# A change to a kernel

A Trainium2 kernel in Tile for eight cores. Each change is traced through the code before it is run; then its result is given, and at the end why.

## The inputs

From the reference program:

~~~python
kernel_name = 'mk_conv_preact_d2_conv_nchw128_r2_6216d5'
~~~

The reference program's inputs, by name, type and shape, before any split over the cores:

~~~text
x: bfloat16 [2, 64, 128, 128]
L0_conv_e0b0c1: bfloat16 [64, 64, 3, 3]
L0_conv_e0b0c2: bfloat16 [64, 64, 3, 3]
L0_conv_e0b1c1: bfloat16 [64, 64, 3, 3]
L0_conv_e0b1c2: bfloat16 [64, 64, 3, 3]
L0_conv_e1b0c1: bfloat16 [64, 64, 3, 3]
L0_conv_e1b0c2: bfloat16 [64, 64, 3, 3]
L0_conv_e1b0ds: bfloat16 [64, 64, 1, 1]
L0_conv_e1b1c1: bfloat16 [64, 64, 3, 3]
L0_conv_e1b1c2: bfloat16 [64, 64, 3, 3]
L0_conv_e2b0c1: bfloat16 [64, 64, 3, 3]
L0_conv_e2b0c2: bfloat16 [64, 64, 3, 3]
L0_conv_e2b0ds: bfloat16 [64, 64, 1, 1]
L0_conv_e2b1c1: bfloat16 [64, 64, 3, 3]
L0_conv_e2b1c2: bfloat16 [64, 64, 3, 3]
L0_conv_dec0w: bfloat16 [64, 64, 2, 2]
L0_conv_dec1w: bfloat16 [64, 64, 2, 2]
L1_conv_w_off: bfloat16 [18, 64, 3, 3]
L1_conv_b_off: bfloat16 [18]
L1_conv_w_def: bfloat16 [64, 64, 3, 3]
~~~

## The kernel

This version passes the check below. Parts that the changes do not touch are left out, as marked.

~~~python
from contextlib import ExitStack
import numpy as np
import concourse.bass as bass
import concourse.tile as tile
from concourse import dve_ops, mybir
from concourse.masks import make_identity
from concourse.replica_groups import get_cc_xor_peer_info
F32 = mybir.dt.float32
BF = mybir.dt.bfloat16
I32 = mybir.dt.int32
U32 = mybir.dt.uint32
AF = mybir.ActivationFunctionType
ALU = mybir.AluOpType
PS = bass.MemoryType.PSUM
BN = float(1.0 / np.sqrt(1.0 + 0.001))
BN2 = BN * BN
BIG = 3.0e38
GROUPS = [list(range(8))]
PAD = 136
RNE = 12582912.0
AHEAD = 7
POOLW = 320
SV = (4, 8, 10, 13, 16)
NPE = 2
S1 = ["e0b0c1", "e0b0c2", "e0b1c1", "e0b1c2", "e1b0c2", "e1b1c1", "e1b1c2", "e2b0c2", "e2b1c1", "e2b1c2"]
S2 = ["e1b0c1", "e2b0c1"]
WPAIRS = [("e0b0c1", "e0b0c2"), ("e0b1c1", "e0b1c2"), ("e1b0c1", "e2b0c1"),
          ("e1b0c2", "e1b1c1"), ("e1b1c2", "e2b0c2"), ("e2b1c1", "e2b1c2")]
def input_shard_spec():
    return {"x": ("core_a", None, None, None)}
def kernel(tc, ins, outs):
    ET = mybir.EngineType
    with tc.manual_schedule(engines={ET.PE, ET.Activation, ET.DVE, ET.Pool, ET.SP}), ExitStack() as keep:
        _body(tc, ins, outs, keep)
def _body(tc, ins, outs, keep):
    nc = tc.nc
    x, out = ins["x"], outs[0]
    W = lambda n: ins["L0_conv_" + n]
    V, A, P, T = nc.vector, nc.scalar, nc.gpsimd, nc.tensor
# ... lines 40 to 45 left out
    pT = conv_ps.enter_context(tc.tile_pool(name="psT", bufs=3, space=PS))
    pC = conv_ps.enter_context(tc.tile_pool(name="psC", bufs=4, space=PS))
    pM = conv_ps.enter_context(tc.tile_pool(name="psM", bufs=1, space=PS))
    xr = ap.tile([128, 20, 128], BF, name="xr")
    x2f = ap.tile([128, 16, 128], BF, name="x2f")
    wn = {}
    def load_pair(a, b, eng):
        t = cp.tile([128, 576], BF, name="wn_" + a)
        eng.dma_start(out=t[0:64, :], in_=W(a).rearrange("o i a b -> o (i a b)"))
        eng.dma_start(out=t[64:128, :], in_=W(b).rearrange("o i a b -> o (i a b)"))
        wn[a] = t
# ... lines 57 to 61 left out
    def rows_of(start, n):
        return x[0, :, bass.ds(start, n), :].rearrange("c (i p) w -> p c i w", p=2)
# ... lines 64 to 75 left out
    wds = cp.tile([128, 64], BF, name="wds")
    nc.sync.dma_start(out=wds[0:64, :], in_=W("e1b0ds").rearrange("o i a b -> o (i a b)"))
    nc.sync.dma_start(out=wds[64:128, :], in_=W("e2b0ds").rearrange("o i a b -> o (i a b)"))
    wdec = cp.tile([128, 2, 256], BF, name="wdec")
# ... lines 80 to 82 left out
    wdefn = cp.tile([64, 576], BF, name="wdefn")
    nc.sync.dma_start(out=wdefn[:], in_=ins["L1_conv_w_def"].rearrange("o i a b -> o (i a b)"))
    woffn = cp.tile([32, 576], BF, name="woffn")
    nc.sync.dma_start(out=woffn[0:18, :], in_=ins["L1_conv_w_off"].rearrange("o i a b -> o (i a b)"))
    Lb = kp.tile([128, 64], BF, name="Lb")
    bo = ins["L1_conv_b_off"].rearrange("(k t) -> t k", t=2)
    ident = kp.tile([128, 128], BF, name="ident")
    mav = cp.tile([128, 128], F32, name="mav")
    mav2 = cp.tile([128, 128], F32, name="mav2")
    smat = cp.tile([32, 2, 32, 2], F32, name="smat")
    L1 = cp.tile([128, 10, 2, 3, 128], BF, name="L1")
    L2 = cp.tile([128, 2, 3, 3, 128], BF, name="L2")
    Loff = kp.tile([128, 2, 3, 64], BF, name="Loff")
    Lds = cp.tile([128, 2, 2, 128], BF, name="Lds")
    Ldec = cp.tile([128, 2, 2, 2, 128], BF, name="Ldec")
    Wp = kp.tile([128, 4, 64], BF, name="Wp")
    W8 = kp.tile([128, 2, 64], BF, name="W8")
    def zero(t, eng=P):
        n = len(t.shape)
        letters = "abcdef"[:n - 1]
        fl = t.rearrange("p %s -> p (%s)" % (" ".join(letters), " ".join(letters))) if n > 2 else t
        eng.memset(fl.bitcast(F32), 0.0)
    def act_tile(n, w, name, pool=ap):
        t = pool.tile([128, n, w + 2], BF, name=name)
        P.memset(t[:, :, 0:w + 2:w + 1], 0.0)
        return t
    epst = cp.tile([128, 1], F32, name="epst")
    warm = cp.tile([128, 1], F32, name="warm")
# ... lines 111 to 115 left out
    P.affine_select(out=smat[:], in_=smat[:], pattern=[[0, 2], [1, 32], [0, 2]],
                    compare_op=ALU.is_equal, fill=0.0, base=0, channel_multiplier=-1)
    X0 = act_tile(20, 128, "X0")
    H1 = act_tile(19, 128, "H1")
# ... lines 120 to 122 left out
    oh = cp.tile([128, 8], F32, name="oh")
    V.memset(oh[:], 0.0)
    V.memset(oh[:, bass.ds(pid_v, 1)], 1.0)
    mk = cp.tile([128, 4], F32, name="mk")
    tmpm = cp.tile([128, 2], F32, name="tmpm")
    V.tensor_add(out=tmpm[:, 0:1], in0=oh[:, 0:1], in1=oh[:, 4:5])
    V.tensor_add(out=tmpm[:, 1:2], in0=oh[:, 3:4], in1=oh[:, 7:8])
    V.memset(mk[:], 1.0)
    for c0, src in ((0, 0), (2, 1)):
        V.tensor_scalar(out=mk[:, c0:c0 + 1], in0=tmpm[:, src:src + 1], scalar1=-1.0, scalar2=1.0, op0=ALU.mult, op1=ALU.add)
    V.tensor_copy(out=mk[0:64, 1:2], in_=mk[0:64, 0:1])
    V.tensor_copy(out=mk[64:128, 3:4], in_=mk[64:128, 2:3])
    mkc = {}
    for nm, v in (("bn", BN), ("bn2", BN2), ("bn5", BN * BN2 * BN2), ("big", BIG)):
        t = cp.tile([128, 4], F32, name="mk_" + nm)
        V.tensor_scalar(out=t[:], in0=mk[:], scalar1=v, scalar2=None, op0=ALU.mult)
        mkc[nm] = t
    lowm = kp.tile([128, 1], F32, name="lowm")
    V.reduce_sum(out=lowm[:], in_=ident[:].rearrange("p (h j) -> p h j", h=2)[:, :, 18:36], axis=mybir.AxisListType.XY)
    V.tensor_scalar(out=lowm[:], in0=lowm[:], scalar1=-1.0, scalar2=None, op0=ALU.mult)
    p16 = kp.tile([128, 8], F32, name="p16")
    m16 = kp.tile([128, 16], F32, name="m16")
    m8 = kp.tile([128, 8], F32, name="m8")
# ... lines 146 to 150 left out
    def ev(e, o, i):
        if e is A:
            A.activation(o, i, AF.Copy)
        else:
            V.tensor_copy(out=o, in_=i)
    def transposed(w, np_, typ):
        ps = pT.tile([128, 3, 128], BF, name="pst")
        v = w[0:np_, :].rearrange("p (i t) -> p t i", t=9)
        for kx in range(3):
            for h in range(2):
                ky = (typ + h) % 3
                T.transpose(ps[h * 64:h * 64 + 64, kx, 0:np_], v[:, ky * 3 + kx, :], ident[0:np_, 0:np_])
        return ps
    J = lambda v: v.rearrange("p k (j o) -> p j k o", j=2)
    def prep_parts(pair):
        a = pair[0]
        t = wn[a]
        if a in S1:
            i0 = S1.index(a)
            js = slice(i0, i0 + 2)
            def f0(e):
                ev(e, lv1[:, js, 0, :, 0, :], J(transposed(t, 128, 0)[:]))
            def f1(e):
                ev(e, lv1[:, js, 1, :, 1, :], J(transposed(t, 128, 1)[:]))
            def f2(e):
                p2 = transposed(t, 128, 2)
                ev(e, lv1[0:64, js, 1, :, 0, :], J(p2[0:64]))
                ev(e, lv1[64:128, js, 0, :, 1, :], J(p2[64:128]))
            return [f0, f1, f2]
        def g1(e):
            p1 = transposed(t, 128, 1)
            ev(e, lv2[:, :, 1, :, 0, :], J(p1[:]))
            ev(e, lv2[:, :, 2, :, 1, :], J(p1[:]))
        def g2(e):
            p2 = transposed(t, 128, 2)
            ev(e, lv2[64:128, :, 0, :, 0, :], J(p2[64:128]))
            ev(e, lv2[64:128, :, 1, :, 1, :], J(p2[64:128]))
        return [g1, g2]
    def prep_ds(e):
        pd = pT.tile([128, 3, 128], BF, name="pst")
        T.transpose(pd[0:64, 0, :], wds[:], ident[:])
        for n in range(2):
            for r in range(2):
                ev(e, Lds[0:64, n, r, r * 64:(r + 1) * 64], pd[0:64, 0, n * 64:(n + 1) * 64])
    def prep_def(e):
        pdf = pT.tile([128, 9, 64], BF, name="pst")
# ... lines 197 to 200 left out
        for h in range(2):
            hp = slice(h * 64, h * 64 + 64)
            for o, i in ((Wp[hp], pdf[hp, h:8:2, :]), (W8[hp, h, :], pdf[hp, 8, :])):
                if e is A:
# ... lines 205 to 207 left out
    def prep_off(typ):
        def f(e):
            p = transposed(woffn, 18, typ)
            for rows, a, rout in {0: [(slice(0, 128), 0, 0)], 1: [(slice(0, 128), 1, 1)],
                                  2: [(slice(0, 64), 1, 0), (slice(64, 128), 0, 1)]}[typ]:
                sv_ = p[rows, :, 0:18].rearrange("p x (k t) -> p x t k", t=2)
                for set_ in range(3):
                    ev(e, Loff[rows, a, :, set_ * 18 + rout * 9:set_ * 18 + rout * 9 + 9], sv_[:, :, 1 if set_ < 2 else 0, :])
        return f
    def keep_warm(n):
        pw = pC.tile([128, 512], F32, name="pc")
        for _ in range(n):
            T.matmul(pw[:], L1[:, 0, 0, 0, :], L1[:, 0:2].rearrange("p n a k m -> p (n a k m)")[:, 0:512], start=True, stop=True)
    pm = pM.tile([128, 128], F32, name="pm")
    sm2 = smat[:].rearrange("g a b c -> g (a b c)")
    T.matmul(pm[:], sm2, sm2, start=True, stop=True)
    A.activation(mav[:], pm[:], AF.Copy, scale=1.0 / 16)
    A.activation(mav2[:], pm[:], AF.Copy, scale=1.0 / 32768)
# ... lines 226 to 229 left out
    def to_e2(mv, name):
        V.scalar_tensor_tensor(out=mv[:, 1:2], in0=mv[:, 0:1], scalar=mv[:, 0:1], in1=mv[:, 1:2], op0=ALU.mult, op1=ALU.add)
    img = T.snap((T.partition_id() // 4) * 4, min_val=0, max_val=4)
    def group_stats(slots, n, avg, name):
        pm_ = pM.tile([128, 128], F32, name="pm")
        T.matmul(pm_[:, 0:8 * n].rearrange("p (a b) -> p a b", a=4), avg[:], slots[:, bass.ds(img, 4), :], start=True, stop=True)
        g = cp.tile([128, 4], F32, name=name)
        V.reduce_sum(out=g[:, 0:2], in_=pm_[:, 0:8 * n].rearrange("p (a b n) -> p b a n", b=2, n=n), axis=mybir.AxisListType.XY)
        V.scalar_tensor_tensor(out=g[:, 2:3], in0=g[:, 0:1], scalar=g[:, 0:1], in1=g[:, 1:2], op0=ALU.mult, op1=ALU.subtract)
        V.tensor_scalar(out=g[:, 2:3], in0=g[:, 2:3], scalar1=0.0, scalar2=None, op0=ALU.min)
        A.activation(g[:, 3:4], g[:, 2:3], AF.Sqrt, bias=epst[:], scale=-1.0)
        V.reciprocal(out=g[:, 1:2], in_=g[:, 3:4])
        return g[:, 0:1], g[:, 1:2]
    st = cp.tile([128, 4, 6], F32, name="st")
    for q in range(4):
        V.bn_stats(out=st[:, q, :], in_=xr[:, 2 + 4 * q:6 + 4 * q, :].rearrange("p a b -> p (a b)"))
    mv1 = cp.tile([128, 2], F32, name="mv1")
    V.bn_aggr(out=mv1[:], in_=st[:].rearrange("p a b -> p (a b)"))
    to_e2(mv1, "sq1")
    mva = cp.tile([128, 8, 2], F32, name="mva")
# ... lines 250 to 262 left out
    rm = cp.tile([128, 2], F32, name="rm")
# ... lines 264 to 269 left out
    code = kp.tile([128, 384], F32, name="code")
    iox = kp.tile([128, 128], BF, name="iox")
    pair2 = kp.tile([128, 64], BF, name="pair2")
    pcol = kp.tile([128, 9], F32, name="pcol")
    dyf = kp.tile([128, 384], BF, name="dyf")
    zrow = kp.tile([128, 64], BF, name="zrow")
    s16 = kp.tile([8, 2, 8, 8], F32, name="s16")
    ones = kp.tile([128, 128], F32, name="ones")
    def far_constants():
        ci = cp.tile([128, 384], I32, name="codei")
        P.iota(ci[:], pattern=[[1, 384]], base=1, channel_multiplier=384)
        P.tensor_copy(out=code[:], in_=ci[:])
        xi2 = cp.tile([128, 128], I32, name="xi2")
        P.iota(xi2[:], pattern=[[1, 128]], base=0, channel_multiplier=0)
        P.tensor_copy(out=iox[:], in_=xi2[:])
        P.tensor_tensor(out=pair2[:], in0=ident[:, 0:64], in1=ident[:, 64:128], op=ALU.add)
# ... lines 286 to 289 left out
        def pstt(out, in0, scalar, in1, op0, op1):
            t = cp.tile([128, in0.free_size()], F32, name="pt%d" % len(pts))
            pts.append(t)
            P.tensor_scalar(out=t[:], in0=in0, scalar1=scalar, scalar2=None, op0=op0)
            P.tensor_tensor(out=out, in0=t[:], in1=in1, op=op1)
# ... lines 295 to 306 left out
        dcon = cp.tile([128, 9, 24], F32, name="dcon")
        dcb = cp.tile([128, 9, 24], BF, name="dcb")
        tab = cp.tile([128, 2, 72], F32, name="dtabc")
        P.memset(dcon[:], 0.0)
        ip = cp.tile([128, 9], I32, name="ip")
        P.iota(ip[:], pattern=[[2, 9]], base=2, channel_multiplier=0)
        ipf = cp.tile([128, 9], F32, name="ipf")
        P.tensor_copy(out=ipf[:], in_=ip[:])
        off = cp.tile([128, 1], F32, name="roff")
# ... lines 316 to 320 left out
        for a in (0, 4):
            P.memset(tab[:, 1, a:a + 28:9], 1.0)
            P.memset(tab[:, 0, 4 + a:4 + a + 28:9], 1.0)
        yv = lambda par, i, p0: tab[:, par, 36:72].rearrange("p (a b) -> p a b", b=4)[:, p0:p0 + 7:2, i:i + 1]
        for par, i, p0 in ((1, 0, 0), (1, 2, 1), (0, 1, 1), (0, 3, 2)):
            P.memset(yv(par, i, p0), 1.0)
        dif = cp.tile([128, 72], F32, name="dtabd")
        P.tensor_sub(out=dif[:], in0=tab[:, 1], in1=tab[:, 0])
# ... lines 329 to 342 left out
    def halo_bufs(buf, w, name):
        own_n = buf.shape[1] - 7
        src = ap.tile([128, 10, 4, w], BF, name=name + "s")
        dst = ap.tile([128, 10, 4, w], BF, name=name + "d")
        zero(src[:])
        for e in (0, 9):
            zero(dst[:, e])
        return buf, w, own_n, src, dst
    halo0 = halo_bufs(F0, 128, "hx0")
    oas = [kp.tile([128, 8, 512], BF, name="oa%d" % i) for i in range(4)]
    fla = kp.tile([128, 8, 1], F32, name="fla")
    for n in range(2):
        for rin in range(2):
            h = slice(rin * 64, rin * 64 + 64)
            for l in range(2):
                P.tensor_copy(out=Ldec[h, n, rin, l, :].rearrange("p (k o) -> p k o", k=2),
# ... lines 359 to 363 left out
    D0 = ap.tile([128, 8, 64], BF, name="D0")
    rt = kp.tile([128, 9, 128], BF, name="rt")
    rtab = nc.dram_tensor("rtab", [2, 192, 408], BF)
    dtab = nc.dram_tensor("dtab", [131, 39, 64], BF)
    xg = nc.dram_tensor("xg", [128, 8, 2048], BF)
    xp = nc.dram_tensor("xp", [128, PAD + 128 + PAD, 64], BF)
    wd = nc.dram_tensor("wd", [4, 9, 2, 2, 256], BF)
    XT = kp.tile([128, 40, 64], BF, name="XT")
    DT = kp.tile([128, 40, 64], BF, name="DT")
    D2T = kp.tile([128, 40, 64], BF, name="D2T")
    hs = ap.tile([128, 10, 256], BF, name="hs")
    hd = ap.tile([128, 10, 256], BF, name="hd")
# ... lines 376 to 382 left out
    kxi = cp.tile([65, 12, 3], I32, name="kxi")
    P.iota(kxi[64:65], pattern=[[0, 12], [1, 3]], base=-1, channel_multiplier=0)
    P.tensor_copy(out=Lb[64:65, 0:36], in_=kxi[64:65].rearrange("p a b -> p (a b)"))
    xo = kp.tile([128, 3, 128], BF, name="xo")
# ... lines 387 to 389 left out
    xi = cp.tile([33, 3, 128], I32, name="xi")
    P.iota(xi[32:33], pattern=[[0, 3], [1, 128]], base=0, channel_multiplier=0)
    P.tensor_copy(out=xo[32:33], in_=xi[32:33])
    negqi = cp.tile([128, 1], I32, name="negqi")
    P.iota(negqi[:], pattern=[[0, 1]], base=0, channel_multiplier=-1)
    negq = kp.tile([128, 1], F32, name="negq")
    P.tensor_copy(out=negq[:], in_=negqi[:])
    sv = cp.tile([128, 2, 18], F32, name="sv")
    for h in range(2):
        P.tensor_tensor(out=sv[:, h], in0=ident[:, h * 64:h * 64 + 18], in1=ident[:, h * 64 + 18:h * 64 + 36], op=ALU.add)
    sel = kp.tile([128, 2, 18, 64], BF, name="sel")
    P.tensor_copy(out=sel[:], in_=sv[:].unsqueeze(3).to_broadcast([128, 2, 18, 64]))
    selw = kp.tile([128, 2, 18, 64], BF, name="selw")
# ... lines 403 to 406 left out
    def conv(groups, w, mms, ev_fn, fe=0):
        for i, n in groups:
            ps = pC.tile([128, 512], F32, name="pc")
            pv = ps[:, 0:n * w].rearrange("p (a b) -> p a b", a=n)
            lst = mms(i, n)
            for j, (l, r) in enumerate(lst):
                T.matmul(pv, l, r, start=(j == 0), stop=(j == len(lst) - 1))
            ev_fn(i, n, pv)
            for _ in range(fe):
                fill.pop(0)(V)
    def split(n, g):
        return [(i, min(g, n - i)) for i in range(0, n, g)]
    def mm_s1(ci, src, w):
        return lambda i, n: [(L1[:, ci, a, kx, :], src[:, i + a:i + a + n, kx:kx + w]) for a in range(2) for kx in range(3)]
    def ev_relu(dst, w, scale, masks, off=0):
        key = {BN: "bn", BN2: "bn2", BN * BN2 * BN2: "bn5"}[scale]
        def f(i0, n, pv):
            j = 0
            while j < n:
                if i0 + j in masks:
                    m = masks[i0 + j]
                    A.activation(dst[:, off + i0 + j, 1:w + 1], pv[:, j, :], AF.Relu, scale=mkc[key][:, m:m + 1])
                    j += 1
                    continue
                k = j
                while k < n and i0 + k not in masks:
                    k += 1
                A.activation(dst[:, off + i0 + j:off + i0 + k, 1:w + 1], pv[:, j:k, :], AF.Relu, scale=scale)
                j = k
        return f
    def ev_res(dst, w, res, roff, masks, off=0):
        def f(i0, n, pv):
            j = 0
            while j < n:
# ... lines 441 to 445 left out
                else:
                    while k < n and i0 + k not in masks:
                        k += 1
                V.custom_op(dve_ops.TENSOR_ADD_SAT, out=dst[:, off + i0 + j:off + i0 + k, 1:w + 1], in0=pv[:, j:k, :],
                                    in1=res[:, i0 + j + roff:i0 + k + roff, 1:w + 1], s0=s0, s1=0.0)
                j = k
        return f
    def halo_send(h):
        buf, w, own_n, src, dst = h
        V.tensor_copy(out=src[:, bass.ds(pid_v + 2, 1), :, :], in_=buf[:, own_n:own_n + 4, 1:w + 1].unsqueeze(1))
        V.tensor_copy(out=src[:, bass.ds(pid_v, 1), 0:3, :], in_=buf[:, 4:7, 1:w + 1].unsqueeze(1))
        sf = src[:].rearrange("p a b c -> p a (b c)")
        df = dst[:].rearrange("p a b c -> p a (b c)")
        with tc.collective(replica_groups=GROUPS, shared_outs=[df[:, 1:9]], sems=1) as cc:
            (recv,) = cc.sems
            inc = cc.remote_dma_broadcast_einops(df[:, 1:9], sf[:, 1:9], remote_sem=recv, rearrange="R p S f -> S p R f")
            cc.wait_inc(recv, inc, acquire=[df[:, 1:9]])
    def halo_recv(h):
        buf, w, own_n, src, dst = h
        V.tensor_scalar(out=buf[:, 0:4, 1:w + 1].unsqueeze(1), in0=dst[:, bass.ds(pid_v, 1), :, :], scalar1=mk[:, 0:1], scalar2=None, op0=ALU.mult)
        A.activation(buf[:, own_n + 4:own_n + 7, 1:w + 1].unsqueeze(1), dst[:, bass.ds(pid_a + 2, 1), 0:3, :], AF.Copy, scale=mk[:, 2:3])
    s1i = S1.index
    conv(split(19, 4), 128, mm_s1(s1i("e0b0c1"), X0, 128), ev_relu(H1, 128, BN2, {0: 0, 1: 1, 17: 3, 18: 2}))
# ... lines 469 to 474 left out
    conv([(4, 4), (8, 4)], 128, *c4)
    for t in oas[0:2]:
        zero(t[:])
    fill.pop(0)(A)
    fill.pop(0)(A)
    def x2f_part(q):
        V.scalar_tensor_tensor(out=x2f[:, 4 * q:4 * q + 4, :], in0=F0[:, 4 * q + 4:4 * q + 8, 1:129], scalar=BN, in1=xr[:, 4 * q + 2:4 * q + 6, :], op0=ALU.mult, op1=ALU.add)
    def level(net, src, bufs, w, names, ns, halo, fe_in, fe_edge, side):
        hb, y1, h2, o = bufs
        n0, n1, n2, n3 = ns
        def mm_s2(i, n):
            return [(L2[:, net, a, kx, :], src[:, 2 * i + a:2 * i + a + 2 * n - 1:2, kx:kx + 2 * w:2]) for a in range(3) for kx in range(3)]
        def mm_c2(i, n):
            l = mm_s1(s1i(names[0]), hb, w)(i, n)
            for r in range(2):
                l.append((Lds[:, net, r, :], src[:, 2 * i + 2 + r:2 * i + 2 + r + 2 * n - 1:2, 1:1 + 2 * w:2]))
            return l
        stages = (
            (n0, mm_s2, ev_relu(hb, w, BN, {0: 0, 1: 1, n0 - 2: 3, n0 - 1: 2})),
            (n1, mm_c2, ev_relu(y1, w, BN if net == 0 else BN * BN2 * BN2, {0: 0, n1 - 1: 2})),
            (n2, mm_s1(s1i(names[1]), y1, w), ev_relu(h2, w, BN2, {0: 1, n2 - 1: 3})),
            (n3, mm_s1(s1i(names[2]), h2, w), ev_res(o, w, y1, 1, {}, off=(4 if net == 0 else 0))),
        )
        for i, (n, mm, ev_) in enumerate(stages):
            if i == halo_at[net]:
                halo_recv(halo)
            if n > 4:
                conv([(2, n - 4)], w, mm, ev_, fe=fe_in[i])
        if halo_at[net] == 4:
            halo_recv(halo)
        for i, (n, mm, ev_) in enumerate(stages):
            conv([(0, 2), (n - 2, 2)], w, mm, ev_)
            for _ in range(fe_edge[i]):
                fill.pop(0)(V)
            for g in side[i]:
                g()
    halo_at = (2, 4)
    xs = [(lambda q=q: x2f_part(q)) for q in range(4)]
    level(0, F0, E1, 64, ("e1b0c2", "e1b1c1", "e1b1c2"), (11, 10, 9, 8), halo0, (1, 1, 1, 1), (0, 0, 0, 0), (xs[0:1], xs[1:2], xs[2:3], []))
    fill.pop(0)(A)
    F1 = E1[3]
    halo_send(halo1)
    for t in oas[2:4]:
        zero(t[:])
    f1s = ap.tile([128, 8, 64], F32, name="f1s")
    V.tensor_scalar(out=f1s[:], in0=F1[:, 4:12, 1:65], scalar1=BN * BN2, scalar2=None, op0=ALU.mult)
    level(1, F1, E2, 32, ("e2b0c2", "e2b1c1", "e2b1c2"), (7, 6, 5, 4), halo1, (1, 1, 0, 0), (0, 0, 0, 0), (xs[3:4], [], [], []))
    Q = E2[3]
    pd0 = pC.tile([128, 512], F32, name="pc")
    pv = pd0[:].rearrange("p (j r w l) -> p r l j w", j=4, r=2, w=32)
    for j, (r, l) in enumerate(((0, 0), (0, 1), (1, 0), (1, 1))):
        T.matmul(pv[:, r, l], Ldec[:, 0, r, l, :], Q[:, :, 1:33], start=(j == 0), stop=(j == 3), skip_group_check=True)
    for h in range(2):
        V.scalar_tensor_tensor(out=D0[:, 4 * h:4 * h + 4], in0=pd0[:, h * 256:h * 256 + 256].rearrange("p (a b) -> p a b", a=4), scalar=0.0, in1=f1s[:, 4 * h:4 * h + 4],
                               op0=ALU.max, op1=ALU.add)
    x2 = kp.tile([128, 16, 128], BF, name="x2")
    sums = cp.tile([128, 2, 4], F32, name="sums")
    sqd = tp.tile([128, 512], BF, name="sqd")
    v2 = lambda t: t.rearrange("p a (b c) -> p a b c", b=2)
    mvb = cp.tile([128, 8, 8], F32, name="mvb")
    with tc.collective(replica_groups=GROUPS, shared_outs=[hd[:, 1:9], mvb[:]], sems=2) as cc:
        rows_sem, stat_sem = cc.sems
        for q in (0, 3, 1, 2):
            pd1 = pC.tile([128, 512], F32, name="pc")
            pv = pd1[:].rearrange("p (j r w l) -> p r l j w", j=2, r=2, w=64)
            for j, (r, l) in enumerate(((0, 0), (0, 1), (1, 0), (1, 1))):
                T.matmul(pv[:, r, l], Ldec[:, 1, r, l, :], D0[:, 2 * q:2 * q + 2, :], start=(j == 0), stop=(j == 3), skip_group_check=True)
            xq = x2[:, 4 * q:4 * q + 4, :]
            V.scalar_tensor_tensor(out=xq, in0=pd1[:].rearrange("p (a b) -> p a b", a=4), scalar=0.0, in1=x2f[:, 4 * q:4 * q + 4, :],
                                   op0=ALU.max, op1=ALU.add, accum_out=sums[:, 0, q:q + 1])
            if q == 3:
                V.tensor_copy(out=v2(hs[:, bass.ds(pid_v, 1), :]), in_=x2[:, 0:2, :].unsqueeze(1))
                V.tensor_copy(out=v2(hs[:, bass.ds(pid_v + 2, 1), :]), in_=x2[:, 14:16, :].unsqueeze(1))
                inc_r = cc.remote_dma_broadcast_einops(hd[:, 1:9], hs[:, 1:9], remote_sem=rows_sem, rearrange="R p S f -> S p R f")
            A.activation(sqd[:], xq.rearrange("p a b -> p (a b)"), AF.Square, accum_out=sums[:, 1, q:q + 1])
        prep_def(A)
        keep_warm(6)
        inc_s = cc.remote_dma_broadcast_einops(mvb[:], sums[:].rearrange("p a b -> p (a b)"), remote_sem=stat_sem, repeat="R p f -> S p R f")
        assert not fill
        cc.wait_inc(rows_sem, inc_r, acquire=[hd[:, 1:9]])
        cc.wait_inc(stat_sem, inc_s, acquire=[mvb[:]])
    mu2, rstd2 = group_stats(mvb, 4, mav2, "g2")
    keep_warm(12)
    rm2 = cp.tile([128, 2], F32, name="rm2")
    V.tensor_scalar(out=rm2[:], in0=mk[:, 0:4:2], scalar1=rstd2, scalar2=None, op0=ALU.mult)
    def norm2(lo, hi):
        V.tensor_scalar(out=X2n[:, lo + 2:hi + 2, 1:129], in0=x2[:, lo:hi, :], scalar1=mu2, scalar2=rstd2, op0=ALU.subtract, op1=ALU.mult)
    V.tensor_scalar(out=X2n[:, 0:2, 1:129].unsqueeze(1), in0=v2(hd[:, bass.ds(pid_v, 1), :]), scalar1=mu2, scalar2=rm2[:, 0:1], op0=ALU.subtract, op1=ALU.mult)
    norm2(0, 12)
    norm2(12, 16)
    V.tensor_scalar(out=X2n[:, 18:20, 1:129].unsqueeze(1), in0=v2(hd[:, bass.ds(pid_v + 2, 1), :]), scalar1=mu2, scalar2=rm2[:, 1:2], op0=ALU.subtract, op1=ALU.mult)
    conv_ps.close()
    conv_pools.close()
    wcl = kp.tile([128, 9, 128], BF, name="wcl")
    with (
        tc.tile_pool(name="psX", bufs=2, space=PS) as pX,
        tc.tile_pool(name="psS", bufs=3, space=PS) as pS,
        tc.tile_pool(name="psO", bufs=1, space=PS) as pO,
        tc.sbuf_pool(name="du", bufs=4) as du,
        tc.sbuf_pool(name="dB", bufs=9) as dB,
        tc.sbuf_pool(name="do", bufs=2) as do,
        tc.sbuf_pool(name="dw", bufs=1) as dw,
    ):
        def offsets(i):
            ps = pS.tile([128, 512], F32, name="ps")
            for h in range(2):
                pv = ps[h * 64:h * 64 + 64, 0:384].rearrange("p (a b) -> p a b", a=3)
                T.matmul(pv, Lb[:], xo[:], start=True, stop=False, skip_group_check=True)
            for j, (a, kx) in enumerate([(a, kx) for a in range(2) for kx in range(3)]):
                for h in range(2):
                    pv = ps[h * 64:h * 64 + 64, 0:384].rearrange("p (a b) -> p a b", a=3)
                    p0 = i + a + 1 + 8 * h
                    T.matmul(pv, Loff[:, a, kx, :], X2n[:, p0:p0 + 3, kx:kx + 128], start=False, stop=(j == 5), skip_group_check=True)
            pv = ps[:, 0:384].rearrange("p (a b) -> p a b", a=3)
            hi = do.tile([128, 3, 128], BF, name="hi")
            A.activation(hi[:], pv, AF.Copy)
            V.scalar_tensor_tensor(out=rt[:, i:i + 3, :], in0=hi[:], scalar=lowm[:], in1=pv, op0=ALU.mult, op1=ALU.add)
            V.tensor_scalar(out=wcl[:, i:i + 3], in0=hi[:], scalar1=-1.0, scalar2=1.0, op0=ALU.max, op1=ALU.min)
        def store_w(c0, n, engs):
            i = 0
            for half in range(2):
                for par in range(2):
                    p0 = 2 * c0 + 1 - par
                    r = half * 64 + 36 + par * 9
                    src = wcl[r:r + 9, p0:p0 + 2 * n, :].rearrange("k (c i) x -> k c (i x)", i=2)
                    dst = wd[c0:c0 + n, :, par, half, :].rearrange("c k x -> k c x")
                    engs[i % len(engs)].dma_start(out=dst, in_=src)
                    i += 1
        steps = [(c, ks) for c in range(4) for ks in ((0, 1), (2, 3), (4, 5), (6, 7), (8,))]
        taps = [(c, k) for c, ks in steps for k in ks]
        Bs, Ss = {}, {}
        state = {"stored": False, "a": 0, "po": None, "sent": 0}
        def store_dy():
            for h in range(2):
                nc.sync.dma_start(out=dyf[64 * h:64 * h + 54], in_=rt[64 * h + 36:64 * h + 54].rearrange("r (t a) x -> r t (a x)", t=3))
        def store_rows(h):
            for j in range(3):
                nc.sync.dma_start(out=rtab[h, 0:162, j * 128:j * 128 + 128].rearrange("(r a) x -> r a x", a=9), in_=rt[64 * h + 18 * j:64 * h + 18 * j + 18])
        def pixel_major(j0, n, e):
            px_ = pS.tile([128, 8, 128], BF, name="ps")
            for j in range(n):
                T.transpose(px_[:, j, :], X2n[:, j0 + j, 1:129], ident[:])
            ev(e, XT[:, 2 * j0:2 * j0 + 2 * n, :], px_[:, 0:n, :].rearrange("p a (b c) -> p (a b) c", b=2))
        def pe_rows(c, k, lhs, src):
            t = pX.tile([128, 2, 512], F32, name="px")
            for par in range(2):
                p0 = 2 * c + 1 - par
                for half in range(2):
                    for mh in range(2):
                        o_ap = t[mh * 64:mh * 64 + 64, par, half * 256:half * 256 + 256].rearrange("p (i x) -> p i x", i=2)
                        T.matmul(o_ap, lhs[:, half, par * 9 + k, :], src[:, p0:p0 + 2, :], start=(half == 0), stop=(half == 1), skip_group_check=True)
            return t[:].rearrange("p a b -> p (a b)")
        def hat(c, k, tt, B):
            A.activation(tt, pe_rows(c, k, sel, rt), AF.Abs, bias=negq[:])
            V.tensor_scalar(out=B[:, 0, :], in0=tt, scalar1=1.0, scalar2=1.0, op0=ALU.min, op1=ALU.subtract)
        def pe_weights(c, k, B, w):
            for sg in range(2):
                V.tensor_tensor(out=B[:, 1 + sg, :], in0=pe_rows(c, k, selw, w[:, sg]), in1=B[:, 0, :], op=ALU.mult)
        wbd = {}
        def prefetch(t):
            if t < len(taps):
                c, k = taps[t]
                wbd[c, k] = du.tile([128, 1024], BF, name="wbd", bufs=AHEAD + 2)
                nc.sync.dma_start(out=wbd[c, k][:], in_=wd[c, k].rearrange("a h x -> (a h x)").unsqueeze(0).to_broadcast([128, 1024]))
        def weights(t):
            c, k = taps[t]
            B = Bs[c, k]
            for e, h in ((P, slice(0, POOLW)), (V, slice(POOLW, 1024))):
                e.tensor_tensor(out=B[:, 2, h], in0=wbd[c, k][:, h], in1=B[:, 0, h], op=ALU.mult)
        def positive(B):
            V.tensor_scalar(out=B[:, 1, :], in0=B[:, 2, :], scalar1=0.0, scalar2=None, op0=ALU.min)
        def stage_a():
            a = state["a"]
            if a > len(taps) + 1:
                return
            state["a"] = a + 1
            if state["stored"]:
                prefetch(a + AHEAD)
            if NPE < a <= len(taps):
                weights(a - 1)
            if a < len(taps):
                c, k = taps[a]
                tt = du.tile([128, 1024], BF, name="tt")
                Bs[c, k] = dB.tile([128, 3, 1024], BF, name="B")
                hat(c, k, tt[:], Bs[c, k])
            if a >= NPE + 2:
                positive(Bs[taps[a - 2]][:])
        def samples(c, cols, tiles, Bs, e=A):
            ps = pS.tile([128, 512], F32, name="ps")
            for yy in range(4):
                base = (1 - yy % 2) * 512 + (yy // 2) * 128
                for n, (j, rows, sh) in enumerate(tiles):
                    for m, (k, half) in enumerate(cols):
                        r = 4 * c + yy + 16 * half + k // 3 - 1 + 4 + sh
                        T.matmul(ps[m * 64:m * 64 + 64, yy * 128:(yy + 1) * 128], rows[:, r], Bs[c, k][:, j, base + half * 256:base + half * 256 + 128],
                                 start=(yy == 0 and n == 0), stop=(yy == 3 and n == len(tiles) - 1), skip_group_check=True)
            S = du.tile([128, 512], BF, name="S")
            used = slice(0, 64 * len(cols))
            ev(e, S[used], ps[used])
            return S
        near = [(0, XT, 0), (1, D2T, 0), (2, DT, -1)]
        def weigh(po, ks, S, first, last=False):
            for half in range(2):
                o = po[half * 64:half * 64 + 64, :]
                if len(ks) == 2:
                    T.matmul(o, Wp[:, ks[0] // 2, :], S[half][:], start=first, stop=last, skip_group_check=True)
                else:
                    T.matmul(o, W8[:, half, :], S[0][:], start=first, stop=last, skip_group_check=True)
        def stage_w(v):
            c, ks = steps[v]
            if ks[0] == 0:
                state["po"] = pO.tile([128, 512], F32, name="po")
            po = state["po"]
            done = len(ks) == 1
            if done:
                add_x2(c, po)
                if c not in accs:
                    add_slots(c, po, False)
            weigh(po, ks, Ss[v], ks[0] == 0, done)
            if done:
                if c in accs:
                    A.activation(accs[c][:], po[:], AF.Copy)
                else:
                    A.activation(obs[c][:], po[:], AF.Copy)
        def add_x2(c, po):
            for half in range(2):
                for par in range(2):
                    pov = po[half * 64:half * 64 + 64, :].rearrange("p (i e x) -> p e i x", i=2, e=2)[:, par]
                    T.matmul(pov, ident[:, par * 64:par * 64 + 64], x2[:, 2 * c + 8 * half:2 * c + 8 * half + 2, :],
                             start=False, stop=False, skip_group_check=True)
        def add_slots(c, po, alone):
            T.matmul(po[:], farl[:, c].rearrange("s h o -> s (h o)"), farr[:].rearrange("s y x -> s (y x)"), start=alone, stop=alone, skip_group_check=True)
        def late_slots(c):
            po = pS.tile([128, 512], F32, name="ps")
            add_slots(c, po, True)
            V.tensor_add(out=obs[c][:], in0=po[:], in1=accs[c][:])
        def send_chunk(c, every=False):
            oa = oas[c]
            if every:
                with tc.collective(replica_groups=GROUPS, shared_outs=[oa[:]], sems=1) as cc:
                    (recv,) = cc.sems
                    inc = cc.remote_dma_broadcast_einops(oa[:], obs[c][:], remote_sem=recv, repeat="R p f -> S p R f")
                    cc.wait_inc(recv, inc, acquire=[oa[:]])
            else:
                cc = state["cc"]
                recv = cc.sems[1 + c]
                for arm in tc.SwitchCoreId([mybir.EngineType.Pool], n=128):
                    rank = arm.logical % 8
                    to = lambda r: get_cc_xor_peer_info(arm.logical - rank + r, r, node_id_4=arm.node_id_4)
                    first = to(rank)
                    cc.remote_dma(oa[:, rank, :], obs[c][:], remote_sem=recv, pid=first.peer_pid,
                                  routing_id=first.peer_routing_id, dma_engine_mask=first.peer_dma_mask)
                    if rank == 0:
                        cc.wait_inc(recv, sum(bin(to(r).peer_dma_mask).count("1") for r in range(8)), acquire=[oa[:]])
            def store(e, im):
                for half in range(2):
                    dst = out[im].rearrange("o (b h c r) w -> h c o b (r w)", b=4, h=2, c=4)[half, c]
                    e.dma_start(out=dst, in_=oa[half * 64:half * 64 + 64, im * 4:im * 4 + 4, :])
            if every:
                for im in range(2):
                    store(nc.sync, im)
            else:
                for arm in tc.SwitchCoreId([mybir.EngineType.SP], n=128):
                    if arm.logical % 8 == 0:
                        for im in range(2):
                            store(nc.sync, im)
        obs = [dw.tile([128, 512], BF, name="ob%d" % c) for c in range(4)]
        accs = {c: dw.tile([128, 512], F32, name="acc%d" % c) for c in range(2)}
        farl = dw.tile([64, 4, 2, 64], BF, name="farl")
        farr = dw.tile([64, 4, 128], BF, name="farr")
        fs = dw.tile([128, 24], F32, name="fs")
        fi = dw.tile([128, 8], I32, name="fi")
        flag = dw.tile([1, 1], I32, name="flag")
        f = lambda j: fs[:, j:j + 1]
        g1 = dw.tile([128, 408], BF, name="g1")
        g2 = dw.tile([128, 64], BF, name="g2")
        eqx = dw.tile([128, 128], BF, name="eqx")
        CODE, X, PX, TF, GT, Q, DD, DY, E, R, F1_, LO, HI = range(13)
        ab = dw.tile([128, 384], BF, name="ab")
        key = dw.tile([128, 384], F32, name="key")
        def far_abs():
            A.activation(ab[:], dyf[:], AF.Abs)
        def far_keys():
            V.scalar_tensor_tensor(out=key[:], in0=ab[:], scalar=1.0, in1=code[:], op0=ALU.is_gt, op1=ALU.mult)
        def far_max():
            k8 = dw.tile([128, 8], F32, name="k8")
            V.max(out=k8[:], in_=key[:])
            kx = dw.tile([128, 16, 8], F32, name="kx")
            V.tensor_tensor(out=kx[:], in0=k8[:].unsqueeze(1).to_broadcast([128, 16, 8]), in1=m16[:].unsqueeze(2).to_broadcast([128, 16, 8]), op=ALU.mult)
            return kx
        def far_groups(kx):
            pt = pS.tile([128, 512], F32, name="ps")
            T.matmul(pt[0:8, 0:128], p16[:], kx[:].rearrange("p j i -> p (j i)"), start=True, stop=True)
            s8 = dw.tile([8, 8], F32, name="s8")
            V.max(out=s8[:], in_=pt[0:8, 0:128])
            return s8
        def far_decode(s8):
            pt = pS.tile([128, 512], F32, name="ps")
            T.matmul(pt[:, 0:8], s16[:].rearrange("g h a i -> g (h a i)"), s8[:], start=True, stop=True)
            k8s = dw.tile([128, 8], F32, name="k8s")
            V.scalar_tensor_tensor(out=k8s[:], in0=pt[:, 0:8], scalar=1.0, in1=m8[:], op0=ALU.mult, op1=ALU.mult, accum_out=f(CODE))
            V.tensor_scalar(out=fi[:, 0:1], in0=f(CODE), scalar1=1.0, scalar2=0.0, op0=ALU.subtract, op1=ALU.max)
            V.tensor_scalar(out=fi[:, 1:2], in0=fi[:, 0:1], scalar1=7, scalar2=None, op0=ALU.arith_shift_right)
            V.tensor_scalar(out=fi[:, 2:3], in0=fi[:, 0:1], scalar1=127, scalar2=None, op0=ALU.bitwise_and)
            V.tensor_copy(out=f(X), in_=fi[:, 2:3])
            V.tensor_scalar(out=eqx[:], in0=iox[:], scalar1=f(X), scalar2=None, op0=ALU.is_equal)
        def far_gather1():
            P.indirect_dma_start(g1[:], None, rtab[:, :, :].rearrange("a b d -> (a b) d"), bass.IndirectOffsetOnAxis(ap=fi[:, 1:2], axis=0))
        jk = dw.tile([128, 3, 128], BF, name="jk")
        def far_pick():
            for j, o in ((2, DY), (0, HI), (1, LO)):
                V.scalar_tensor_tensor(out=jk[:, j], in0=g1[:, j * 128:j * 128 + 128], scalar=1.0, in1=eqx[:], op0=ALU.mult, op1=ALU.mult, accum_out=f(o))
        def far_weights():
            V.scalar_tensor_tensor(out=f(PX), in0=f(HI), scalar=0.5, in1=f(LO), op0=ALU.add, op1=ALU.add)
            V.scalar_tensor_tensor(out=f(GT), in0=f(DY), scalar=-1.0, in1=f(DY), op0=ALU.mult, op1=ALU.max)
            V.tensor_scalar(out=f(PX), in0=f(PX), scalar1=-0.5, scalar2=128.5, op0=ALU.max, op1=ALU.min)
            V.tensor_scalar(out=f(R), in0=f(DY), scalar1=0.0, scalar2=3.0, op0=ALU.is_gt, op1=ALU.mult)
            V.tensor_scalar(out=f(TF), in0=f(PX), scalar1=RNE, scalar2=RNE, op0=ALU.add, op1=ALU.subtract)
            V.scalar_tensor_tensor(out=f(R), in0=f(R), scalar=pcol[:, 8:9], in1=g1[:, 384:385], op0=ALU.add, op1=ALU.add)
            V.tensor_scalar(out=f(DD), in0=f(DY), scalar1=-1.0, scalar2=1.0, op0=ALU.max, op1=ALU.min)
# ... lines 795 to 801 left out
        def far_gather2():
            P.indirect_dma_start(g2[:], None, dtab[:, :, :].rearrange("a b c -> (a b) c"), bass.IndirectOffsetOnAxis(ap=fi[:, 4:5], axis=0))
        def far_values():
            vx = dw.tile([128, 9, 64], BF, name="vx")
            V.scalar_tensor_tensor(out=vx[:], in0=g2[:].unsqueeze(1).to_broadcast([128, 9, 64]), scalar=f(E),
                                   in1=g1[:, 385:394].unsqueeze(2).to_broadcast([128, 9, 64]), op0=ALU.mult, op1=ALU.mult)
            return vx
        def far_rhs():
            V.tensor_tensor(out=farr[:], in0=eqx[0:64].unsqueeze(1).to_broadcast([64, 4, 128]),
                            in1=g1[0:64, 402:406].unsqueeze(2).to_broadcast([64, 4, 128]), op=ALU.mult)
        def far_project(vx):
            pt = pS.tile([128, 512], F32, name="ps")
            vxf = vx[:].rearrange("p k c -> p (k c)")
            for i in range(5):
                m = 128 if i < 4 else 64
                T.matmul(pt[0:m, i * 64:i * 64 + 64], vxf[:, i * 128:i * 128 + m], pair2[:], start=(i == 0), stop=(i == 4), skip_group_check=True)
            vt = dw.tile([128, 5, 64], BF, name="vt")
            A.activation(vt[:, 0:4].rearrange("p a b -> p (a b)"), pt[:, 0:256], AF.Copy)
            A.activation(vt[0:64, 4], pt[0:64, 256:320], AF.Copy)
            return vt
        def far_out(vt):
            pt = pS.tile([128, 512], F32, name="ps")
            for i in range(4):
                T.matmul(pt[0:64, 0:64], vt[:, i, :], Wp[:, i, :], start=(i == 0), stop=False, skip_group_check=True)
            T.matmul(pt[0:64, 0:64], vt[0:64, 4, :], W8[0:64, 0, :], start=False, stop=True, skip_group_check=True)
            V.scalar_tensor_tensor(out=farl[:].rearrange("s c h o -> s (c h) o"), in0=pt[0:64, 0:64].unsqueeze(1).to_broadcast([64, 8, 64]), scalar=fs[0:64, DD:DD + 1],
                                   in1=g1[0:64, 394:402].unsqueeze(2).to_broadcast([64, 8, 64]), op0=ALU.mult, op1=ALU.mult)
        def share_flag():
            cc = state["cc"]
            inc = cc.remote_dma_broadcast_einops(fla[:], f(F1_), remote_sem=cc.sems[0], repeat="R p f -> S p R f")
            cc.wait_inc(cc.sems[0], inc, acquire=[fla[:]])
        def far_flag():
            pt = pS.tile([128, 512], F32, name="ps")
            T.matmul(pt[:, 0:8], ones[:], fla[:].rearrange("p a b -> p (a b)"), start=True, stop=True)
            V.reduce_sum(out=f(Q), in_=pt[:, 0:8], axis=mybir.AxisListType.X)
            V.tensor_scalar(out=f(DD), in0=f(Q), scalar1=0.0, scalar2=None, op0=ALU.is_le)
            V.tensor_scalar(out=flag[:], in0=fs[0:1, Q:Q + 1], scalar1=0.0, scalar2=None, op0=ALU.is_gt)
        def general_loop():
            fl = nc.values_load(flag[0:1, 0:1], min_val=0, max_val=1)
            with tc.If(fl > 0):
# ... lines 842 to 850 left out
                mx = dw.tile([128, 4], F32, name="mx")
                V.tensor_reduce(out=mx[:, 0:1], in_=dyf[:], op=ALU.max, axis=mybir.AxisListType.X, apply_absolute_value=True)
                idf = dw.tile([128, 128], F32, name="idf")
                V.tensor_scalar(out=idf[:], in0=ident[:], scalar1=mx[:, 0:1], scalar2=None, op0=ALU.mult)
                pt = pS.tile([128, 512], F32, name="ps")
                T.matmul(pt[0:1, 0:128], ones[:, 0:1], idf[:], start=True, stop=True)
                V.tensor_reduce(out=mx[0:1, 1:2], in_=pt[0:1, 0:128], op=ALU.max, axis=mybir.AxisListType.X)
                ji = dw.tile([1, 1], I32, name="ji")
                V.tensor_scalar(out=ji[:], in0=mx[0:1, 1:2], scalar1=1.0, scalar2=131.0, op0=ALU.add, op1=ALU.min)
                jt = dw.tile([128, 1], F32, name="jt")
# ... lines 861 to 863 left out
                wj = dw.tile([128, 2, 9, 128], BF, name="wj")
                xw = dw.tile([128, 40, 64], BF, name="xw")
                dj = dw.tile([128, 2, 39, 64], BF, name="dj")
                nj = nc.values_load(ji[0:1, 0:1], min_val=1, max_val=132)
                with tc.For_i(1, nj, 1) as j:
# ... lines 869 to 877 left out
                    for c in range(4):
                        Bj = {}
                        far = [(1, dj[:, 0], 0), (2, dj[:, 1], -1)]
                        for cc_, ks in steps[5 * c:5 * c + 5]:
                            for k in ks:
                                tt = du.tile([128, 1024], BF, name="tt")
                                Bj[c, k] = dB.tile([128, 3, 1024], BF, name="B")
                                hat(c, k, tt[:], Bj[c, k])
                                pe_weights(c, k, Bj[c, k], wj)
                            if len(ks) == 2:
                                S = [samples(c, [(ks[0], h), (ks[1], h)], far, Bj) for h in range(2)]
                            else:
                                S = [samples(c, [(8, 0), (8, 1)], far, Bj)]
                            po = pS.tile([128, 512], F32, name="ps")
                            weigh(po, ks, S, True, True)
                            V.tensor_add(out=fb[:, c], in0=fb[:, c], in1=po[:])
                for c in range(4):
                    V.tensor_add(out=obs[c][:], in0=obs[c][:], in1=fb[:, c])
                for c in range(4):
                    send_chunk(c, every=True)
        def near_weights(c, k, B):
            V.tensor_tensor(out=B[:, 2, :], in0=pe_rows(c, k, selw, wcl), in1=B[:, 0, :], op=ALU.mult)
        def sub_rows2(*rs):
            for r0, r1 in rs:
                V.tensor_sub(out=D2T[:, r0:r1, :], in0=DT[:, r0:r1, :], in1=DT[:, r0 - 1:r1 - 1, :])
        def sub_rows(*rs):
            for r0, r1 in rs:
                V.tensor_sub(out=DT[:, r0:r1, :], in0=XT[:, r0 + 1:r1 + 1, :], in1=XT[:, r0:r1, :])
        def first_hat(k):
            tt = du.tile([128, 1024], BF, name="tt")
            Bs[0, k] = dB.tile([128, 3, 1024], BF, name="B")
            hat(0, k, tt[:], Bs[0, k])
        offsets(0)
        store_w(0, 1, [nc.sync, P])
# ... lines 912 to 915 left out
        pixel_major(8, 8, A)
        near_weights(0, 0, Bs[0, 0])
        offsets(3)
        first_hat(1)
        near_weights(0, 1, Bs[0, 1])
        offsets(6)
        sub_rows((2, 9), (18, 25))
        positive(Bs[0, 0])
        sub_rows2((3, 9), (19, 25))
        positive(Bs[0, 1])
        state["a"] = NPE
        stage_a()
# ... lines 928 to 930 left out
        store_w(1, 3, [nc.sync])
        state["stored"] = True
        for t in range(9, state["a"] + AHEAD):
            prefetch(t)
# ... lines 935 to 976 left out
        with tc.collective(replica_groups=GROUPS, shared_outs=[fla[:]] + [t[:] for t in oas], sems=5) as state["cc"]:
            for v, (c, ks) in enumerate(steps):
                stage_a()
                if len(ks) == 2:
                    s0 = samples(c, [(ks[0], 0), (ks[1], 0)], near, Bs)
                    stage_a()
                    s1 = samples(c, [(ks[0], 1), (ks[1], 1)], near, Bs, A)
                    Ss[v] = (s0, s1)
                else:
                    Ss[v] = (samples(c, [(ks[0], 0), (ks[0], 1)], near, Bs),)
                if v:
                    stage_w(v - 1)
# ... lines 989 to 993 left out
~~~

## The check

Each version is built for the chip and then run in the instruction-level simulator with its race detector on. The run must end, and the outputs must be finite and agree with the reference within bounds. A version can fail by a data race, a semaphore race, a deadlock, NaN or inf, wrong values, a read of memory that it has not written, or a refusal by the build. The simulator fills memory that was never written with NaN and refuses most reads of bytes that still belong to an earlier tile. Tile gives a tile its slot at its first write; tiles of one tag take their slots in the order in which the code first writes them, while other ready work may be reordered; a deadlock over slots is found when the kernel is built. The race detector takes semaphore waits and drains, with what follows from them, as order. Queue order serves between TensorE's matmuls and transposes, except in the row-tile case below; on another engine it does not order a compute instruction's write after an earlier compute instruction's read, whatever the distance. It also counts as data races, when nothing orders them, two engines on one PSUM bank and 32-partition quadrant, reads included; two matmuls from different row tiles of one tiling mode into one bank and quadrant; and two Pool instructions in which different Q7 cores both read or both write the same 16 partitions, the cores being counted from each operand's start partition. A wait on an engine's compute instruction covers its earlier compute instructions. Most reads of SBUF or PSUM bytes last written under another tensor's name are refused, padding included.

## Change 1, to the kernel above

~~~diff
--- before.py
+++ after.py
@@ -617,12 +617,14 @@
             ev(e, XT[:, 2 * j0:2 * j0 + 2 * n, :], px_[:, 0:n, :].rearrange("p a (b c) -> p (a b) c", b=2))
         def pe_rows(c, k, lhs, src):
             t = pX.tile([128, 2, 512], F32, name="px")
-            for par in range(2):
-                p0 = 2 * c + 1 - par
+            for first in range(2):
                 for half in range(2):
+                    par = first ^ half
+                    p0 = 2 * c + 1 - par
+                    rows = slice(half * 64, half * 64 + 64)
                     for mh in range(2):
                         o_ap = t[mh * 64:mh * 64 + 64, par, half * 256:half * 256 + 256].rearrange("p (i x) -> p i x", i=2)
-                        T.matmul(o_ap, lhs[:, half, par * 9 + k, :], src[:, p0:p0 + 2, :], start=(half == 0), stop=(half == 1), skip_group_check=True)
+                        T.matmul(o_ap, lhs[rows, half, par * 9 + k, :], src[rows, p0:p0 + 2, :], start=(first == 0), stop=(first == 1), skip_group_check=True)
             return t[:].rearrange("p a b -> p (a b)")
         def hat(c, k, tt, B):
             A.activation(tt, pe_rows(c, k, sel, rt), AF.Abs, bias=negq[:])
~~~

### Trace

1. Hunk, one place, `pe_rows`. The outer loop becomes `first`, and `par = first ^ half` moves inside `half`. `p0` moves with it. A new `rows` is 0:64 or 64:128. The operands shrink from 128 partitions to `lhs[rows, half, par * 9 + k, :]` and `src[rows, p0:p0 + 2, :]`. The flags become `start=(first == 0)`, `stop=(first == 1)`. Touched: the `px` tile of pool psX (PSUM, `[128, 2, 512]` F32), and as readers `sel`/`rt` from `hat`, `selw`/`wcl` from `near_weights`, `w` from `pe_weights`. No tag, shape or semaphore line changes.

2. PSUM geometry. 512 F32 is 2 KiB, so `t[:, 0]` is one bank (b0) and `t[:, 1]` the next (b1). Each matmul writes 64 partitions (`mh` 0: quadrants 0-1; `mh` 1: quadrants 2-3) and 256 columns, `half*256` onward. The tile size is unchanged, so no space is added.

3. Does cutting K from 128 to 64 lose a term? `sv[:, h]` is `ident[:, h*64:h*64+18]` plus `ident[:, h*64+18:h*64+36]`. Its nonzeros lie in partitions h*64 to h*64+35. `sel` broadcasts `sv`, so for `half` every nonzero is inside `rows`. The dropped partitions contributed zeros. `selw` is filled in left-out lines, so its support cannot be confirmed here. `hat` is reached first in any case.

4. Operand legality. `lhs[rows, ...]` is 64 partitions by 64 columns, and `src[rows, ...]` is 64 by 2 by 128. Both start at partition 0 or 64, and the output starts at 0 or 64. These are legal tile positions, lhs and rhs share a start partition, and N is 256. The build has no visible ground for refusal. `rt` and `sel` are read on a subset of partitions read before, so no new unwritten bytes appear.

5. The eight matmuls by hand, c=0, k=0 (row tile, bank, columns, start):
 m1 and m2: first 0, half 0, par 0: row 0, b0, 0:256, start True, `mh` 0 then 1.
 m3 and m4: first 0, half 1, par 1: row 64, b1, 256:512, start True.
 m5 and m6: first 1, half 0, par 1: row 0, b1, 0:256, start False.
 m7 and m8: first 1, half 1, par 0: row 64, b0, 256:512, start False.
 Every (par, half) pair occurs once, with `p0` 1 for par 0 and 0 for par 1, as before.

6. Do the flags still give right values when executed in this order? In b1, m3 clears the bits of quadrants 0-1 and sets those of columns 256:512. m5, without start, finds columns 0:256 clear and overwrites. b0 goes likewise with m1 then m7. In program order the numbers are right. That makes each bank's second write depend on coming after the first, which clears.

7. What orders m3 before m5? Both write b1, quadrants 0-1. m3 reads its operands from partitions 64:128 (row tile 64), m5 from 0:64 (row tile 0). Both are K=64, M=64, so one tiling mode. The pair m1 and m7 in b0 is the same, and m4/m6 and m2/m8 repeat both in quadrants 2-3. The only instructions between m3 and m5 are m4's matmul and its weight load. No semaphore wait, drain or other engine's step stands between. The swap `first ^ half` keeps neighbours m2 and m3 in different banks, but m4 does not separate m3 from m5: it uses row tile 64 and the other column tile.

8. Can queue order close it? The Trainium skill's PSUM page says different row tiles may not access the same PSUM bank at the same time, that software must synchronize them, and that such writes into one bank and quadrant raise the collision error. The tensor engine page reports matmuls finishing in pc order, yet also says that row-tiled ones run concurrently with starts about 4 ns apart, so their writes overlap. The check excludes row tiles from queue order too. Within one tile the framework gives two TensorE instructions queue order only. Nothing closes the question: m3 and m5 race.

9. Previously every matmul here spanned all 128 partitions, hence one row tile, and queue order served. The consumers (`A.activation` in `hat`, `tensor_tensor` in `near_weights` and in `pe_weights`) still depend on the whole tile, and psX rotation with bufs=2 is unaffected.

10. Weighing. Operands, bits in program order and space hold. The two row tiles share each bank and quadrant with no wait, and this happens in the first `pe_rows` call on every schedule. The forecast is a data race reported between matmuls of row tiles 0 and 64 on one `px` bank. What remains uncertain is only whether the builder adds an unseen wait.

Verdict before the run: it fails with a data race (chance of passing: 10 in 100).

### Result

The version failed with a data race.

~~~text
concourse.bass_interp.WorkerRaceCondition: Worker process crashed during simulation: 1 (exit code 1), 2 (exit code 1), 3 (exit code 1), 4 (exit code 1), 5 (exit code 1), 6 (exit code 1), 7 (exit code 1), 8 (exit code 1)
Worker 1 raised bass_rust.PsumBankConflict: PSUM bank conflict (core 0): PE WRITE(px_1221) and the earlier PE WRITE(px_1221) both use PSUM bank 1, partitions 0-31, and nothing orders them: the earlier instruction is PE instruction #989 and engine PE is only synchronized with PE instructions through #967. PSUM collision: two Tensor Engine matmuls from different row tiles (stationary operands at SBUF partitions 64 and 0, tiling mode 64x64) write the same PSUM bank quadrant (partitions 0-63 and 0-63) without ordering. The PE array runs different row tiles of one tiling mode concurrently; on trn2  [cut]
Prior Instruction I-1224 :  PE Matmult out=[dt.float32@px_1221_set+768:[[1024, 64], [1, 256]]] in=[dt.bfloat16@rt_422_set+73728:[[1152, 64], [1, 256]], dt.bfloat16@sel_455_set+149184:[[2304, 64], [1, 64]]] start_tensor_calc=True stop_tensor_calc=False tile_size=(64, 64) tile_position=(64, 0) ldweights=False  layer=timed_kernel
Current Instruction I-1226 :  PE Matmult out=[dt.float32@px_1221_set+512:[[1024, 64], [1, 256]]] in=[dt.bfloat16@rt_422_set:[[1152, 64], [1, 256]], dt.bfloat16@sel_455_set+576:[[2304, 64], [1, 64]]] start_tensor_calc=False stop_tensor_calc=True tile_size=(64, 64) tile_position=(0, 0) ldweights=False  layer=timed_kernel
Prior Instruction Traceback:
File "kernel.py", line 34, in kernel
_body(tc, ins, outs, keep)
File "kernel.py", line 917, in _body
first_hat(0)
File "kernel.py", line 911, in first_hat
hat(0, k, tt[:], Bs[0, k])
File "kernel.py", line 630, in hat
A.
~~~

## Trying a fix

Step 7 found this: I-1224 is m3, row tile 64, and I-1226 is m5, row tile 0, both in bank 1 of px_1221, partitions 0-31, unordered. A repair must give each `half` its own bank, so the column order changes in `pe_rows`, `samples` and `store_w` together.

~~~diff
--- before.py
+++ after.py
@@ -598,5 +598,5 @@
                     r = half * 64 + 36 + par * 9
                     src = wcl[r:r + 9, p0:p0 + 2 * n, :].rearrange("k (c i) x -> k c (i x)", i=2)
-                    dst = wd[c0:c0 + n, :, par, half, :].rearrange("c k x -> k c x")
+                    dst = wd[c0:c0 + n, :, half, par, :].rearrange("c k x -> k c x")
                     engs[i % len(engs)].dma_start(out=dst, in_=src)
                     i += 1
@@ -624,5 +624,5 @@
                     rows = slice(half * 64, half * 64 + 64)
                     for mh in range(2):
-                        o_ap = t[mh * 64:mh * 64 + 64, par, half * 256:half * 256 + 256].rearrange("p (i x) -> p i x", i=2)
+                        o_ap = t[mh * 64:mh * 64 + 64, half, par * 256:par * 256 + 256].rearrange("p (i x) -> p i x", i=2)
                         T.matmul(o_ap, lhs[rows, half, par * 9 + k, :], src[rows, p0:p0 + 2, :], start=(first == 0), stop=(first == 1), skip_group_check=True)
             return t[:].rearrange("p a b -> p (a b)")
@@ -665,9 +665,9 @@
             ps = pS.tile([128, 512], F32, name="ps")
             for yy in range(4):
-                base = (1 - yy % 2) * 512 + (yy // 2) * 128
+                base = (1 - yy % 2) * 256 + (yy // 2) * 128
                 for n, (j, rows, sh) in enumerate(tiles):
                     for m, (k, half) in enumerate(cols):
                         r = 4 * c + yy + 16 * half + k // 3 - 1 + 4 + sh
-                        T.matmul(ps[m * 64:m * 64 + 64, yy * 128:(yy + 1) * 128], rows[:, r], Bs[c, k][:, j, base + half * 256:base + half * 256 + 128],
+                        T.matmul(ps[m * 64:m * 64 + 64, yy * 128:(yy + 1) * 128], rows[:, r], Bs[c, k][:, j, base + half * 512:base + half * 512 + 128],
                                  start=(yy == 0 and n == 0), stop=(yy == 3 and n == len(tiles) - 1), skip_group_check=True)
             S = du.tile([128, 512], BF, name="S")
~~~

Row tile 0 now writes only bank 0 and row tile 64 only bank 1; within each bank queue order puts the `start` matmul first. Hats, weights and `wd` all carry columns as (half, par, i, x), and `samples` reads them so. Shapes, tags and space stay. The risk is a left-out line that depends on the old column order, or `selw` reaching outside `rows`; both look unlikely. Chance of passing: 88 in 100.

The patched version passed the check.

The pass confirms that a bank per `half` removes the conflict and that `samples` and `store_w` follow the new column order (not run on a chip). It cures the fault with no added wait and gives up nothing of the change: 64-row operands and alternating row tiles stay. The try said that a repair must give each `half` its own bank; that was too strong, since a wait between the two row tiles' writes, or operands of all 128 partitions again, would also end the conflict, at the price of that wait or of the change itself. No hunk was tested alone. Calling a wider reach of `selw` unlikely was a guess at left-out lines. The pass does not show that `general_loop` ran its guarded part.

## Why change 1 failed

The deciding rule is on the Trainium skill's PSUM page and in the message: writes from different row tiles of one mode into one PSUM bank and quadrant need an order that TensorE queue order does not give.

The bank choice by `par` was safe before because every matmul in `pe_rows` took all 128 partitions, one row tile.

A chip would be harmed (not run): that page measured error 1004 for such writes at 4 or more fp32 columns, and here each writes 256.

The trace in hindsight. The forecast was right. Step 7 decided it by naming m3 against m5 in b1, and step 8 ruled out queue order.

Step 3 left the support of `selw` open because its fill is left out. The patched version passes with the same `lhs[rows, ...]`, and `near_weights(0, 0, Bs[0, 0])` reads `selw` through it, which settles it for the values that the check compares. The closing doubt about an unseen wait is settled: the message says nothing orders the pair.

To carry over. When a change cuts a matmul's operands to partition slices, work out the row tile of each matmul and check that no two row tiles of one tiling mode write one PSUM bank and quadrant without a wait or a drain that orders them; alternating banks between neighbouring instructions is not enough.
